# A change to a kernel

A Trainium2 kernel in raw Bass. Each change is traced through the code before it is run; then its result is given, and at the end why.

## The inputs

From the reference program:

~~~python
kernel_name = 'mk_flamingo_gated_d2_seqx_r8_b286d2'
~~~

The reference program's inputs, by name, type and shape:

~~~text
x: float32 [4, 256, 128]
ctx_512: float32 [4, 512, 64]
g_xattn: float32 [2]
g_ffn: float32 [2]
L0_xattn_Wk: float32 [128, 128]
L0_xattn_bk: float32 [128]
L0_xattn_Wq: float32 [128, 128]
L0_xattn_bq: float32 [128]
L0_xattn_Wv: float32 [128, 128]
L0_xattn_bv: float32 [128]
L0_xattn_Wck: float32 [64, 128]
L0_xattn_bck: float32 [128]
L0_xattn_Wcq: float32 [128, 128]
L0_xattn_bcq: float32 [128]
L0_xattn_Wcv: float32 [64, 128]
L0_xattn_bcv: float32 [128]
L0_xattn_Wp: float32 [128, 128]
L0_xattn_bp: float32 [128]
L0_ffn_gate_w: float32 [8, 128]
L0_ffn_wi_gate: float32 [8, 512, 128]
L0_ffn_wi_up: float32 [8, 512, 128]
L0_ffn_wo: float32 [8, 128, 512]
L1_xattn_Wq: float32 [128, 128]
L1_xattn_bq: float32 [128]
L1_xattn_Wk: float32 [64, 128]
L1_xattn_bk: float32 [128]
L1_xattn_Wv: float32 [64, 128]
L1_xattn_bv: float32 [128]
L1_ffn_Wg: float32 [8, 128]
L1_ffn_bg: float32 [8]
L1_ffn_w1: float32 [8, 256, 128]
L1_ffn_w2: float32 [8, 128, 128]
~~~

## The kernel

This version passes the check below. Parts that the changes do not touch are left out, as marked.

~~~python
from contextlib import ExitStack
import concourse.bass as bass
from concourse import mybir
F32 = mybir.dt.float32
BF16 = mybir.dt.bfloat16
U32 = mybir.dt.uint32
ALU = mybir.AluOpType
ACT = mybir.ActivationFunctionType
AX = mybir.AxisListType
P = 128
BANK = 512
EPS = 1e-5
# ... lines 13 to 17 left out
def flamingo_gated_kernel(nc, a, out):
    B, S, D = a["x"].shape
# ... lines 20 to 23 left out
    NT = B * S // P
    QT = S // P
    NC = B * SC // P
    CT = SC // P
    TOK = B * S
    E = a["L0_ffn_gate_w"].shape[0]
# ... lines 30 to 47 left out
    with ctx:
        def sb(name, shape, dt=F32):
            return ctx.enter_context(nc.sbuf_tensor(name, shape, dt))
        def sem(name):
            return ctx.enter_context(nc.semaphore(name))
        x_sb = sb("x_sb", [P, NT, D])
# ... lines 54 to 74 left out
        tanh_g = sb("tanh_g", [P, 4])
# ... lines 76 to 92 left out
        h_t = sb("h_t", [P, TOK])
# ... lines 94 to 101 left out
        N_P_PARTS = P_BATCHES * 3 * XW // (2 * BANK)
        N_P_MORE = NPT - 2 * (2 * XW // BANK) - N_P_PARTS
        p_more = sb("p_more", [P, N_P_MORE * BANK])
        p_slots = [x.rearrange("p (s n) -> p s n", n=BANK)[:, i, :]
                   for x, m in ((qk[:, :, :].rearrange("p s n -> p (s n)"), 2 * XW // BANK),
                                (qk_r[:, :, :].rearrange("p s n -> p (s n)"), 2 * XW // BANK),
                                (p_more[:, :], N_P_MORE),
                                (parts[:, 0:P_BATCHES].rearrange("p b c n -> p (b c n)")[:, 0:N_P_PARTS * 2 * BANK]
                                 .bitcast(F32), N_P_PARTS)) for i in range(m)]
        ot_sb = sb("ot_sb", [P, BANK])
# ... lines 112 to 118 left out
        y_sb, y_t = h_sb, h_t
        x1_sb = sb("x1_sb", [P, NT, D])
        c_sb = x1_sb[:, :, :].rearrange("p t (u d) -> p (t u) d", d=DC)
# ... lines 122 to 130 left out
        comb = sb("comb", [P, NT, E])
        def q_place(first, n):
            return qcat[:, :].rearrange("p a b n -> p (a b n)").bitcast(F32)[:, first:first + n]
        def k_place(slot, first, n):
            return kcat[:, slot].rearrange("p b n -> p (b n)").bitcast(F32)[:, first:first + n]
# ... lines 136 to 156 left out
        back_at = sb("back_at", [P, E, 3], U32)
        spare = parts[:, :, :, :].rearrange("p b c n -> p (b c n)").bitcast(F32)
        xs = spare[:, 0:E * 3 * (D + 1)].rearrange("p (e t d) -> p e t d", e=E, t=3)
        raw1_f = spare[:, E * 3 * (D + 1):E * 3 * (D + 1) + N_SPARE * EW]
        def raw_f(e):
            return k_place(e // 2, e % 2 * EW, EW) if e < E - N_SPARE else raw1_f[:, (e - E + N_SPARE) * EW:(e - E + N_SPARE + 1) * EW]
        def w_t_f(e):
            return k_place(3, e * EW, EW) if e < 2 else raw_f(e - 2)
        raw = [raw_f(e).rearrange("p (m n d) -> p m n d", m=3, n=NF0) for e in range(E)]
        w_t = [w_t_f(e).rearrange("p (m f) -> p m f", m=3) for e in range(E)]
        hh = q_place(0, 2 * NF0 * SLOTS).rearrange("p (s f k) -> p s f k", s=2, f=NF0)
        hh1 = q_place(0, 2 * BANK).rearrange("p (s k) -> p s k", s=2)
        xs_t = p_more[:, 0:2 * SLOTS].rearrange("p (s k) -> p s k", s=2)
        AFTER_HH = 2 * NF0 * SLOTS
        eo = q_place(AFTER_HH, 2 * 3 * D).rearrange("p (s t d) -> p s t d", s=2, t=3)
        got = sb("got", [P, 2, NT, D])
# ... lines 173 to 179 stand in the diff
        w1_t = k_place(0, 0, E * 3 * P).rearrange("p (e m f) -> p e m f", e=E, m=3)
        p1 = qk[:, :, 0:SC]
        p1_t = qk_r[:, :, 0:SC]
        s1_nmax = sb("s1_nmax", [P, NT])
        s1_sum = sb("s1_sum", [P, NT])
        s1_rec = sb("s1_rec", [P, NT])
        psum = ctx.enter_context(nc.psum_tensor("psum", [P, 8 * BANK], F32))
        def bank(i, n=1):
            return psum[:, i * BANK:(i + n) * BANK]
        in_x = [sem(f"in_x{i}") for i in range(2)]
        in_ctx = [sem(f"in_ctx{i}") for i in range(2)]
        in_wck = sem("in_wck")
        in_wq = sem("in_wq")
        in_w = sem("in_w")
        wide_in = sem("wide_in")
        in_late = sem("in_late")
# ... lines 196 to 214 left out
        split_in = sem("split_in")
        mrow_in = [sem(f"mrow_in{n}") for n in range(2 * B)]
        s2_full = sem("s2_full")
        p_in = sem("p_in")
        masked = sem("masked")
        pv_done = sem("pv_done")
        ot_in = sem("ot_in")
        o_full = sem("o_full")
        o_clear = sem("o_clear")
        y_tail = sem("y_tail")
        rec_in = sem("rec_in")
        y_in = sem("y_in")
        xb_in = sem("xb_in")
        yt_full = sem("yt_full")
        yt_in = sem("yt_in")
        gw_in = sem("gw_in")
# ... lines 231 to 237 stand in the diff
        lg_full = [sem(f"lg_full{i}") for i in range(2)]
        gap_in = [sem(f"gap_in{i}") for i in range(2)]
        e_gap_in = [sem(f"e_gap_in{i}") for i in range(2)]
        pick_in = sem("pick_in")
        zeroed = sem("zeroed")
        put_in = sem("put_in")
        back_in = sem("back_in")
        put_out = sem("put_out")
        xs_in = [sem(f"xs_in{e}") for e in range(E)]
        xt_full = sem("xt_full")
        xt_in = sem("xt_in")
        eo_out = [sem(f"eo_out{i}") for i in range(2)]
        got_in = [[sem(f"got_in{s}{k}") for k in range(2)] for s in range(2)]
        count_full = sem("count_full")
        raw_in = [sem(f"raw_in{e}") for e in range(E)]
        raw1_in = sem("raw1_in")
        tr_full = [sem(f"tr_full{i}") for i in range(2)]
        wt_in = [sem(f"wt_in{i}") for i in range(2)]
        gu_full = [sem(f"gu_full{i}") for i in range(2)]
        sg_in = [sem(f"sg_in{i}") for i in range(2)]
        hh_in = [sem(f"hh_in{i}") for i in range(2)]
        dn_full = [sem(f"dn_full{i}") for i in range(2)]
        dn_taken = [sem(f"dn_taken{i}") for i in range(2)]
# ... lines 261 to 270 left out
        stored = sem("stored")
# ... lines 272 to 276 left out
            def link(ins):
                count[0] += 1
                ins.then_inc(s, 1)
                eng.wait_ge(s, count[0])
# ... lines 281 to 316 left out
        turn_at = {u[1]: i for i, u in enumerate(pass1) if u[0] == "turn"}
        turn_at[NPART - 1] = len(pass1)
        split_after = {b: max(i for i, u in enumerate(pass1) if u[0] != "turn" and u[1] == b)
# ... lines 320 to 328 left out
        NHT = TOK // BANK
        TPH = BANK // P
# ... lines 331 to 340 left out
        TAKE_AT = 9
        N_ZERO = 2
        FAR = 1.0e6
        N_CONSTS = 13
        DOWN_AFTER = 1
        KV1_BANK = [2, 3, 4, 5] * 2
        N_IN_LATE = 10
        N_IN_WCK, N_IN_WQ, N_IN_W = 2, 6, 7
        UNITS1 = [(s, e) for s in range(NHT) for e in range(E)]
        CHOOSE_AFTER, WEIGH_AFTER = 2, 3
        HALF_AFTER = 1
        DN_BANK = [6, 7, 1, 0]
        W_BANK = [4, 5]
        HT_BANK, Q1_BANK = [0, 7], [4, 6]
        W1_BANK = [0, 1, 0, 1, 0, 5, 6, 5]
        LAST_DOWN = [6, 7, 1]
# ... lines 357 to 362 stand in the diff
        COUNT_BANK = [0, 7]
        GW_AT = 2 * P
        RSTD_AFTER, RSTD_PUT = 3 * H + 2 * QUAD - 1, 8
        def every(cat, b, r):
            return cat[r:P:GROUP, b]
        def lay_out_q(b):
            for r in range(NPROD):
                yield every(qcat, b, r), parts[:, b, Q_PART[r], 0:QW]
        def lay_out_k(b, first, end):
            for r in range(NPROD):
                yield every(kcat, b, r)[:, :, first:end], parts[:, b, K_PART[r], QW + first:QW + end]
        SPLIT_DVE = 2
        SPLIT_POOL = 1
        def wait_laid(eng, b):
            eng.wait_ge(cat_in[b], 16 * 2 * NPROD)
            if b == 0:
# ... lines 379 to 402 left out
        def _(sp):
            x_in, c_in = a["x"].rearrange("b (t p) d -> p (b t) d", p=P), a["ctx_512"].rearrange("b (t p) d -> p (b t) d", p=P)
            sp.dma_start(x_sb[:, 0:QT, :], x_in[:, 0:QT, :]).then_inc(in_x[0], 16)
            sp.dma_start(c_sb[:, 0:CT, :], c_in[:, 0:CT, :]).then_inc(in_ctx[0], 16)
            for w, name in ((w_q, "Wq"), (w_cq, "Wcq"), (w_k, "Wk")):
                sp.dma_start(w[:, :], a["L0_xattn_" + name]).then_inc(in_wq, 16)
            sp.dma_start(x_sb[:, QT:NT, :], x_in[:, QT:NT, :]).then_inc(in_x[1], 16)
            sp.dma_start(c_sb[:, CT:NC, :], c_in[:, CT:NC, :]).then_inc(in_ctx[1], 16)
            def pad(b):
                for r in (M_ROW, M_ROW + 1):
                    sp.dma_start(every(kcat, b, r), ones_b[:, :]).then_inc(pad_in[b], 16)
                    sp.dma_start(every(qcat, b, r), zeros[:, 0:QW // 2].bitcast(BF16)).then_inc(pad_in[b], 16)
            def lay_out_batch(b):
                sp.wait_ge(parts_in, b + 1)
                for q, k in zip(lay_out_q(b), lay_out_k(b, 0, KW)):
                    for dst, src in (q, k):
                        sp.dma_start(dst, src).then_inc(cat_in[b], 16)
            sp.wait_ge(zero_in, 2)
            pad(0)
            sp.wait_ge(early_in, 1)
            for dst, src in lay_out_k(0, S, KW):
                sp.dma_start(dst, src).then_inc(cat_in[0], 16)
            sp.wait_ge(early_in, 2)
            for dst, src in lay_out_q(0):
                sp.dma_start(dst, src).then_inc(cat_in[0], 16)
            sp.wait_ge(parts_in, 1)
            for dst, src in lay_out_k(0, 0, S):
                sp.dma_start(dst, src).then_inc(self_in, 16)
            count = [0]
            def load(dst, src):
                sp.dma_start(dst, src).then_inc(in_late, 16)
# ... lines 434 to 445 left out
            def load_experts(b):
                if b < 3:
                    sp.wait_ge(s2_full, 3 * H * (b + 1))
                for e in (2 * b, 2 * b + 1):
                    for m, w in enumerate(expert_weights(e)):
                        sp.dma_start(raw[e][:, m, :, :], w).then_inc(raw_in[e], 16)
# ... lines 452 to 455 left out
            for n in range(NPART):
                sp.wait_ge(s1_free, turn_at[n] + 1)
                for par in range(PAR):
# ... lines 459 to 461 left out
                    if n % 2 == 0 and par == 0:
                        sp.wait_ge(pad_in[n // 2], 16 * 4)
                    sp.dma_start(dst[:, PP * (n % 2):PP * (n % 2 + 1), :],
# ... lines 465 to 471 left out
                if n in (2, 3):
                    for rows, w in zero_rows[n - 2:n - 1]:
                        n_each = rows.shape[0] * rows.shape[1] // P // w
                        sp.dma_start(rows.rearrange("r d -> (r d)").rearrange("(p m w) -> p m w", p=P, w=w),
# ... lines 476 to 479 left out
            sp.wait_ge(pv_done, NG)
            load_experts(3)
            sp.wait_ge(put_out, 16 * 2 * NT)
            for e in range(E):
                first = e * SLOTS
                sp.dma_start(xs[:, e, 0:2, :], rows_in[first:first + 2 * P, :].rearrange("(p t) d -> p t d", t=2))\
                    .then_inc(xs_in[e], 16)
                sp.dma_start(xs[0:ST_ROWS[2], e, 2, :], rows_in[first + 2 * P:first + SLOTS, :]).then_inc(xs_in[e], 16)
            w1 = a["L1_ffn_w1"].rearrange("e (m p) d -> m p e d", m=2)
            raw1_of = [w1[0], w1[1], a["L1_ffn_w2"].rearrange("e d f -> d e f")]
            sp.wait_ge(tr_full[0], 3 * E)
            for m in range(3):
                sp.dma_start(raw1[:, :, m, :], raw1_of[m]).then_inc(raw1_in, 16)
            for i in range(2):
                sp.wait_ge(eo_out[i], 16 * 3 * (E // 2))
            back = rows_back.rearrange("(k t p) d -> k p t d", k=2, p=P)
            for s in range(NHT):
                half = slice(s * TPH, (s + 1) * TPH)
# ... lines 498 to 507 stand in the diff
            made = [0]
            def const(ins):
                made[0] += 1
                ins.then_inc(consts, 1)
                pool.wait_ge(consts, made[0])
            link(pool.memset(ident[:, :], 0.0))
            const(pool.affine_select(out=ident[:, :], in_=ident[:, :], pattern=[[-1, P]], compare_op=ALU.not_equal,
                                     fill=1.0, base=0, channel_multiplier=1))
            const(pool.memset(half_neg[:, :], -0.5))
            const(pool.memset(c_t[DC:DC + 1, 0:SC], 1.0))
            pool.memset(ones_b[:, :], 1.0).then_inc(zero_in, 1)
            def rstd_group(i, first, end):
                tiles = slice(first, end)
                pool.wait_ge(stats_in[i], end)
                link(pool.tensor_scalar(ln_rstd[:, tiles], ln_mv[:, tiles, 1], EPS, None, ALU.add))
                pool.tensor_tensor(ln_rstd[:, tiles], ln_rstd[:, tiles], half_neg[:, tiles],
# ... lines 524 to 548 left out
            link(pool.tensor_scalar(rank_off[:, :], rank_off[:, :], CAPACITY - 0.5, float(TOK), ALU.is_ge, ALU.mult))
            const(pool.tensor_scalar(rank_off[:, :], rank_off[:, :], -1.0, None, ALU.add))
# ... lines 551 to 562 left out
            def normalise(n):
                pool.wait_ge(rec_in, n + 1)
                link(pool.tensor_tensor(o_n[:, n % 2].rearrange("p k h d -> p (k h) d"),
                                        o_sb[:, n % 2].rearrange("p k h d -> p (k h) d")[:, :, 0:HD],
                                        o_rec[:, n % 2].rearrange("p k h -> p (k h)").unsqueeze(2)
                                        .to_broadcast([P, 2 * QT * QUAD, HD]), ALU.mult))
                b, at = n // (H // QUAD), n % (H // QUAD) * QUAD * HD
                pool.tensor_tensor(y_sb[:, QT * b:QT * (b + 1), at:at + QUAD * HD],
                                   o_n[:, n % 2, 0:QT].rearrange("p t h d -> p t (h d)"),
                                   o_n[:, n % 2, QT:2 * QT].rearrange("p t h d -> p t (h d)"),
                                   ALU.add).then_inc(y_in, 1)
            def add_bias():
                pool.wait_ge(in_late, 16 * N_IN_LATE)
                pool.wait_ge(tanh_in, 1)
                link(pool.tensor_tensor(b_p[:, :], b_p[:, :], bp_v[:, :], ALU.add))
                link(pool.tensor_scalar(bp_g[:, :], b_p[:, :], tanh_g[:, 0:1], None, ALU.mult))
                pool.tensor_tensor(x1_sb[:, :, :], x_sb[:, :, :], bp_g[:, :].unsqueeze(1).to_broadcast([P, NT, D]),
                                   ALU.add).then_inc(xb_in, 1)
            def split_max(n):
                pool.wait_ge(s1_free, split_after[n] + 1)
                whole = nmax[:, n % 2].rearrange("p t r q k -> p (t r) (q k)")
                part = [nmax_p[:, n % 2, :, i, :] for i in range(3)]
                link(pool.tensor_copy(part[0], whole))
                link(pool.tensor_tensor(nmax_r[:, :, :], whole, part[0], ALU.subtract))
# ... lines 587 to 621 left out
            for e in range(E):
                pool.wait_ge(dn_taken[0], e + 1)
                for t in range(NST):
                    if e == E - 1 and t > 0:
                        pool.wait_ge(dn_taken[0], E + t)
# ... lines 627 to 634 left out
        def _(act):
# ... lines 636 to 649 left out
            for j, (kind, i) in enumerate(jobs):
# ... lines 651 to 671 left out
                if kind == "ct":
                    act.activation(c_t[0:DC, i * BANK:(i + 1) * BANK], src[0:DC, :], ACT.Copy).then_inc(job_act, 1)
                elif kind == "xt":
                    act.activation(h_t[:, i * S:(i + 1) * S], src[:, 0:S], ACT.Copy).then_inc(job_act, 1)
# ... lines 676 to 700 left out
            act.activation(tanh_g[:, :], gates[:, :], ACT.Tanh).then_inc(tanh_in, 1)
# ... lines 702 to 708 left out
            for i in range(N_P_PARTS):
                for n in range(i * 2 * BANK // (3 * XW), ((i + 1) * 2 * BANK - 1) // (3 * XW) + 1):
# ... lines 711 to 718 left out
            for u in range(3 * NHEAD):
                head, w = 2 * (u // 6) + u % 2, (S + P if u % 6 < 2 else BANK)
# ... lines 721 to 732 left out
            def take_ht(i):
                act.wait_ge(ht_full[i], 1)
                act.activation(h_t[:, 0:BANK], bank(0), ACT.Copy).then_inc(ht_act[i], 1)
# ... lines 736 to 744 left out
            def routed_experts():
                def take_down(e):
                    act.wait_ge(dn_full[0], e + 1)
                    if e >= 2:
                        act.wait_ge(eo_out[e % 2], 48 * (e // 2))
                    act.activation(eo[:, e % 2, 0:2], bank(6)[:, 0:2 * D].rearrange("p (t d) -> p t d", t=2), ACT.Copy)
                    for side in range(2):
                        ins = act.activation(eo[0:HALF, e % 2, 2, side * HALF:(side + 1) * HALF],
                                             bank(6)[side * HALF:(side + 1) * HALF, 2 * D:2 * D + HALF], ACT.Copy)
                    ins.then_inc(dn_taken[0], 1)
                for e in range(E):
                    for f in range(NF0):
                        i = NF0 * e + f
                        act.wait_ge(gu_full[0], i + 1)
                        if i >= 2:
                            act.wait_ge(hh_in[0], i - 1)
                        act.activation(sg[:, i % 2, 0:SLOTS], bank(2 + 2 * (i % 2))[:, 0:SLOTS],
                                       ACT.Silu).then_inc(sg_in[0], 1)
                        if f == DOWN_AFTER and e > 0:
                            take_down(e - 1)
                act.wait_ge(eo_out[(E - 1) % 2], 48 * ((E - 1) // 2))
                for t in range(NST - 1):
                    act.wait_ge(dn_full[0], E + t)
                    act.activation(eo[:, (E - 1) % 2, t], down_bank(E - 1, t)[:, t * D:(t + 1) * D],
                                   ACT.Copy).then_inc(dn_taken[0], 1)
                act.wait_ge(dn_full[0], E + 2)
                for side in range(2):
                    ins = act.activation(eo[0:HALF, (E - 1) % 2, 2, side * HALF:(side + 1) * HALF],
                                         down_bank(E - 1, 2)[side * HALF:(side + 1) * HALF, 2 * D:2 * D + HALF], ACT.Copy)
                ins.then_inc(dn_taken[0], 1)
            def dense_experts():
# ... lines 776 to 785 stand in the diff
                if n == WEIGH_AT:
                    weigh(0)
                take_weights(n // 3, n % 3)
            routed_experts()
            for j in range(2 * B):
                act.wait_ge(kv1_full, j + 1)
                src = bank(KV1_BANK[j])
                if j < B:
                    act.activation(k1_t[:, j * BANK:(j + 1) * BANK], src, ACT.Copy).then_inc(kv1_act, 1)
                else:
                    dst = v1[:, CT * (j - B):CT * (j - B + 1), :]
                    act.activation(dst, src.rearrange("p (t d) -> p t d", t=CT), ACT.Copy).then_inc(kv1_act, 1)
            act.activation(table[:, :], half_neg[:, 0:1], ACT.Exp)
            def take_weights1(e):
                act.wait_ge(tr_full[1], e + 1)
                act.activation(w1_t[:, e], bank(W1_BANK[e])[:, 0:3 * P].rearrange("p (m f) -> p m f", m=3),
                               ACT.Copy).then_inc(wt_in[1], 1)
            for e in range(E - 3):
                take_weights1(e)
            def take_rows(s):
                act.wait_ge(ht_full[2], s + 1)
                act.activation(h_t[:, s * BANK:(s + 1) * BANK], bank(HT_BANK[s]), ACT.Copy).then_inc(ht_act[2], 1)
# ... lines 808 to 828 left out
        def _(dve):
# ... lines 830 to 834 left out
            def halves(s):
                return range(s * TPH, (s + 1) * TPH)
            def statistics(i, s, x):
                tiles = range(*groups_of(i)[s])
                for t in tiles:
                    ins = dve.bn_stats(ln_stats[:, t, :], x[:, t, :])
                link(ins)
                for t in tiles:
                    dve.bn_aggr(ln_mv[:, t, :], ln_stats[:, t, :]).then_inc(stats_in[i], 1)
            def normalise(i, s, x):
                dve.wait_ge(rstd_in[i], s + 1)
                for t in range(*groups_of(i)[s]):
                    dve.tensor_scalar(h_sb[:, t, :], x[:, t, :], ln_mv[:, t, 0:1], ln_rstd[:, t:t + 1],
                                      ALU.subtract, ALU.mult).then_inc(h_in[i], 1)
            dve.memset(zeros[:, :], 0.0).then_inc(zero_in, 1)
            dve.wait_ge(in_x[0], 16)
            statistics(0, 0, x_sb)
            dve.wait_ge(in_wck, 16 * N_IN_WCK)
            permute(w_perm[0:DC + 1, 3, :], w_ck)
            normalise(0, 0, x_sb)
# ... lines 855 to 858 left out
            statistics(0, 1, x_sb)
            def split(b, first, end, last):
                cols = slice(first, end)
                link(dve.tensor_copy(parts[:, b, 0, cols], qk[:, b, cols]))
                ins = dve.tensor_tensor(qk_r[:, b, cols], qk[:, b, cols], parts[:, b, 0, cols], ALU.subtract)
                if last:
# ... lines 865 to 868 left out
                link(dve.tensor_copy(parts[:, b, 1, cols], qk_r[:, b, cols]))
                ins = dve.tensor_tensor(parts[:, b, 2, cols], qk_r[:, b, cols], parts[:, b, 1, cols], ALU.subtract)
                ins.then_inc(parts_in if last else early_in, 1)
            dve.wait_ge(job_act, taken_count(job_at("ck", 0)))
            split(0, QW + S, XW, False)
            statistics(0, 2, x_sb)
            normalise(0, 1, x_sb)
            dve.wait_ge(job_act, taken_count(job_at("q", 0)))
            split(0, 0, QW, False)
            normalise(0, 2, x_sb)
# ... lines 879 to 884 left out
            def split_max(n):
                dve.wait_ge(s1_free, split_after[n] + 1)
                whole = nmax[:, n % 2].rearrange("p t r q k -> p (t r) (q k)")
                part = [nmax_p[:, n % 2, :, i, :] for i in range(3)]
                link(dve.tensor_copy(part[0], whole))
                link(dve.tensor_tensor(nmax_r[:, :, :], whole, part[0], ALU.subtract))
# ... lines 891 to 905 left out
            for i, u in enumerate(pass1):
# ... lines 907 to 929 left out
            def divide_last(n):
# ... lines 931 to 934 left out
                link(dve.tensor_tensor(o_n[:, n % 2], turned[:, :, :, 0:HD],
                                       o_rec[:, n % 2].unsqueeze(3).to_broadcast([P, 2 * QT, QUAD, HD]), ALU.mult))
                b, at = n // (H // QUAD), n % (H // QUAD) * QUAD * HD
                dve.tensor_tensor(y_sb[:, QT * b:QT * (b + 1), at:at + QUAD * HD],
                                  o_n[:, n % 2, 0:QT].rearrange("p t h d -> p t (h d)"),
                                  o_n[:, n % 2, QT:2 * QT].rearrange("p t h d -> p t (h d)"),
                                  ALU.add).then_inc(y_tail, 1)
# ... lines 942 to 945 left out
            def add_projected(number, place, at, first, end):
                rows = x1_sb[:, first:end, :].rearrange("p t d -> p (t d)")
                dve.wait_ge(proj_full, number)
                dve.scalar_tensor_tensor(out=rows, in0=bank(place)[:, at:at + (end - first) * P], scalar=tanh_g[:, 0:1], in1=rows,
                                         op0=ALU.mult, op1=ALU.add).then_inc(x1_in, 1)
            def take_ht(i):
                dve.wait_ge(ht_full[i], 2)
                dve.tensor_copy(h_t[:, BANK:TOK], bank(1)).then_inc(ht_dve[i], 1)
            def choose(layer, group=0, first=0, end=NT):
                tiles, n = slice(first, end), end - first
                dve.wait_ge(lg_full[layer], group + 1)
                src = bank(LG_BANK[layer][group])[:, first * E:end * E].rearrange("p (t e) -> p t e", t=n)
                if layer == 0:
                    link(dve.tensor_copy(lg[:, tiles, :], src))
                else:
                    link(dve.tensor_tensor(lg[:, tiles, :], src, b_g[:, :].unsqueeze(1).to_broadcast([P, n, E]), ALU.add))
# ... lines 962 to 964 left out
                dve.tensor_tensor(gap[:, tiles], top[:, tiles, 1], top[:, tiles, 0], ALU.subtract).then_inc(gap_in[layer], 1)
                for t in range(first, end):
                    ins = dve.max_index(top_i[:, t, :], top[:, t, :], lg[:, t, :])
                link(ins)
                link(dve.tensor_copy(top_f[:, :, tiles], top_i[:, tiles, 0:2].rearrange("p t k -> p k t")))
                link(dve.tensor_tensor(pick[:, :, tiles, :],
                                       iota_e[:, :].unsqueeze(1).unsqueeze(1).to_broadcast([P, 2, n, E]),
                                       top_f[:, :, tiles].unsqueeze(3).to_broadcast([P, 2, n, E]), ALU.is_equal))
                if layer == 0:
                    dve.tensor_copy(pick_b[:, :, tiles, :], pick[:, :, tiles, :]).then_inc(pick_in, 1)
            def weigh(layer):
                dve.wait_ge(e_gap_in[layer], 1)
                link(dve.tensor_scalar(w_top[:, 1, :], e_gap[:, :], 1.0, None, ALU.add))
                link(dve.reciprocal(w_top[:, 0, :], w_top[:, 1, :]))
                link(dve.tensor_tensor(w_top[:, 1, :], w_top[:, 0, :], e_gap[:, :], ALU.mult))
            def combine():
                link(dve.tensor_tensor(pick[:, :, :, :].rearrange("p k t e -> p (k t) e"),
                                       pick[:, :, :, :].rearrange("p k t e -> p (k t) e"),
# ... lines 983 to 988 stand in the diff
                n = end - first
                def of(x):
                    return x[:, :, first:end]
                link(dve.scalar_tensor_tensor(out=of(slot_base), in0=of(top_f), scalar=float(SLOTS),
                                              in1=of(slot_base), op0=ALU.mult, op1=ALU.add))
                dve.wait_ge(count_full, group + 1)
                link(dve.tensor_tensor(chosen[:, :, first:end, :],
                                       bank(COUNT_BANK[group])[:, 0:2 * n * E].rearrange("p (k t e) -> p k t e", k=2, t=n),
                                       pick[:, :, first:end, :], ALU.mult))
                link(dve.tensor_reduce(of(cnt), chosen[:, :, first:end, :], AX.X, ALU.add))
                dve.tensor_scalar(of(valid), of(cnt), float(CAPACITY) + 0.5, None, ALU.is_le)
                link(dve.tensor_tensor(of(slot), of(slot_base), of(cnt), ALU.add))
                link(dve.scalar_tensor_tensor(out=of(put_f), in0=of(valid), scalar=-FAR, in1=of(slot),
                                              op0=ALU.mult, op1=ALU.add))
                link(dve.tensor_scalar(of(put_f), of(put_f), FAR, None, ALU.add))
                dve.tensor_copy(of(put_at), of(put_f)).then_inc(put_in, 1)
            def weigh_routed():
                weigh(0)
                link(dve.tensor_tensor(flat(w_top), flat(w_top), flat(valid), ALU.mult))
                link(dve.tensor_scalar(flat(w_top), flat(w_top), tanh_g[:, 2:3], None, ALU.mult))
            def ways_back():
                for e in range(E):
                    dve.wait_ge(xs_in[e], 16 * 2)
                for rows, tiles in ((slice(0, P), slice(0, 2)), (slice(0, ST_ROWS[2]), slice(2, NST))):
                    number = xs[rows, :, tiles, D]
                    f, n = back_f[rows, :, tiles], tiles.stop - tiles.start
                    link(dve.tensor_scalar(f, number, 0.0, FAR, ALU.is_equal, ALU.mult))
                    link(dve.tensor_tensor(f, f, number, ALU.add))
                    link(dve.tensor_tensor(f, f, rank_off[rows, tiles].unsqueeze(1)
                                           .to_broadcast([rows.stop, E, n]), ALU.add))
                    dve.tensor_copy(back_at[rows, :, tiles], f).then_inc(back_in, 1)
            def routed_experts():
# ... lines 1021 to 1024 left out
                for e in range(E):
                    for f in range(NF0):
                        i = NF0 * e + f
                        dve.wait_ge(sg_in[0], i + 1)
                        if f == 0 and e >= 2:
                            dve.wait_ge(dn_full[0], e - 1)
                        dve.tensor_tensor(hh[:, e % 2, f, 0:SLOTS], bank(3 + 2 * (i % 2))[:, 0:SLOTS],
                                          sg[:, i % 2, 0:SLOTS], ALU.mult).then_inc(hh_in[0], 1)
                        if f == 2 and e + 1 < E:
                            take_rows(e + 1)
                    if e == 0:
                        ways_back()
                for s in range(NHT):
                    dve.wait_ge(got_in[s][0], 16)
                    for t in halves(s):
                        ins = dve.scalar_tensor_tensor(out=x_sb[:, t, :], in0=got[:, 0, t, :],
                                                       scalar=w_top[:, 0, t:t + 1], in1=x1_sb[:, t, :],
                                                       op0=ALU.mult, op1=ALU.add)
                    link(ins)
                    dve.wait_ge(got_in[s][1], 16)
                    for t in halves(s):
                        ins = dve.scalar_tensor_tensor(out=x_sb[:, t, :], in0=got[:, 1, t, :],
                                                       scalar=w_top[:, 1, t:t + 1], in1=x_sb[:, t, :],
                                                       op0=ALU.mult, op1=ALU.add)
                    link(ins)
                    if s == 1:
# ... lines 1051 to 1084 stand in the diff
                        take_ht(3)
                    if i == CHOOSE_AFTER:
                        choose(1)
                    if i == WEIGH_AFTER:
                        weigh(1)
# ... lines 1090 to 1096 stand in the diff
            dve.wait_ge(s1_full, len(pass1) + 1)
            take_turned(NPART - 1, bank(0))
            divide_last(TAIL)
            take_rows_turned(y_t, yt_full, yt_in, ((1, 0, 0, 0, 4), (2, 1, 0, 4, EARLY)))
            dve.tensor_copy(gw_t[:, :, :], bank(1)[:, GW_AT:GW_AT + 2 * E].rearrange("p (l e) -> p l e", l=2))
            dve.tensor_copy(b1_col[:, :], bank(1)[:, GW_AT + 2 * E:GW_AT + 2 * E + 1]).then_inc(gw_in, 1)
            dve.wait_ge(xb_in, 1)
            take_values(TAIL + 1)
            add_projected(1, 0, 0, 0, 4)
            add_projected(2, 1, 2 * P, 4, EARLY)
            dve.wait_ge(x1_in, 2)
            statistics(1, 0, x1_sb)
            divide_last(TAIL + 1)
            normalise(1, 0, x1_sb)
            take_values(TAIL + 2)
            take_rows_turned(h_t, ht_full[1], ht_dve[1], ((1, 0, 0, 0, 4), (2, 1, 0, 4, EARLY)))
# ... lines 1113 to 1122 left out
            statistics(1, 1, x1_sb)
            normalise(1, 1, x1_sb)
            take_rows_turned(h_t, ht_full[1], ht_dve[1], ((3, 0, 0, EARLY, NT),))
# ... lines 1126 to 1132 left out
            def add_values(t):
                dve.wait_ge(o1_full, t + 1)
                dve.scalar_tensor_tensor(out=x1_sb[:, t, :], in0=bank(4 + t % 2)[:, 0:D], scalar=s1_rec[:, t:t + 1],
                                         in1=x_sb[:, t, :], op0=ALU.mult, op1=ALU.add).then_inc(x3_in, 1)
                if t % TPH == TPH - 1:
                    dve.wait_ge(x3_in, t + 1)
                    statistics(3, t // TPH, x1_sb)
            max1(0)
            normalise(2, 1, x_sb)
            for t in range(NT):
# ... lines 1143 to 1149 left out
                link(dve.tensor_tensor(s1_rec[:, t:t + 1], s1_rec[:, t:t + 1], tanh_g[:, 1:2], ALU.mult))
                if t >= 1:
                    add_values(t - 1)
                if t == NT - 2:
                    normalise(3, 0, x1_sb)
# ... lines 1155 to 1157 left out
        def _(pe):
            pe.wait_ge(consts, 1)
            def project(j):
                kind, i = jobs[j]
                before = [n for n in range(j) if job_bank[n] == job_bank[j]]
                if before:
                    wait_taken(pe, before[-1])
# ... lines 1165 to 1176 left out
                elif kind == "q":
                    wait_taken(pe, job_at("xt", i))
                    for c in range(2):
                        ins = pe.matmul(dst[:, c * S:(c + 1) * S], w_perm[:, c, :],
                                        h_t[:, i * S:(i + 1) * S], start=True, stop=True)
                elif kind == "k":
                    ins = pe.matmul(dst[:, 0:S], w_perm[:, 2, :],
                                    h_t[:, i * S:(i + 1) * S], start=True, stop=True)
# ... lines 1185 to 1191 left out
                elif kind == "v":
                    if i == 0:
                        pe.wait_ge(in_w, 16 * N_IN_W)
                    for t in range(QT):
                        tok = (QT * i + t) * P
                        ins = pe.matmul(dst[:, t * P:(t + 1) * P], h_t[:, tok:tok + P], w_v[:, :],
# ... lines 1198 to 1216 left out
            def pass1_unit(i):
# ... lines 1218 to 1232 left out
                if kind != "cross":
                    w = BANK // heads
                    for turn in range(2):
                        for n in range(heads):
                            for par in range(PAR):
                                rows = slice(64 * par, 64 * par + 64)
                                shift = slice(64 * (1 + par - turn), 64 * (1 + par - turn) + P)
# ... lines 1240 to 1242 left out
                for n in range(heads):
                    for par in range(PAR):
                        half = slice(64 * par, 64 * par + 64)
                        q, k = qcat[half, b, heads * g + n], kcat[half, b, heads * g + n]
# ... lines 1247 to 1256 left out
            def scores2(step):
# ... lines 1258 to 1264 left out
                for c in range(2):
                    for par in range(PAR):
                        half = slice(64 * par, 64 * par + 64)
                        dst, q, k = s2_bank(s2_place[2 * step + par]), qcat[half, b, g], kcat[half, b, g]
# ... lines 1269 to 1278 left out
            def values(n, r, heads=range(QUAD)):
# ... lines 1280 to 1291 left out
                for j in heads:
# ... lines 1293 to 1295 left out
                    if r < 2:
                        p = p[:, (0 if r == 0 else S):(S if r == 0 else S + P)]
                        cols, v = slice(r * P, S), QT * b + r
                    else:
                        c = r - 2
                        p = p[:, (c % 2) * S:(c % 2 + 1) * S]
                        cols, v = slice(S, 2 * S), NT + CT * b + c
                    ins = pe.matmul(bank(o_bank(n))[32 * j:32 * j + HA, cols], v_aug[:, v, h, :], p,
# ... lines 1304 to 1351 left out
            def route_rows(taken, place, first, end):
                pe.wait_ge(ht_dve[1], taken)
                for t in range(first, end):
                    ins = pe.matmul(bank(place)[:, t * E:(t + 1) * E], h_t[:, t * P:(t + 1) * P], gw_t[:, 0, :],
# ... lines 1356 to 1428 left out
            def transpose_half(i, s):
                for t in range(TPH):
                    pe.wait_ge(h_in[i], s * TPH + t + 1)
                    ins = pe.transpose(bank(s)[:, t * P:(t + 1) * P], h_sb[:, s * TPH + t, :], ident[:, :])
                ins.then_inc(ht_full[i], 1)
            def router():
                for t in range(NT):
                    pe.wait_ge((ht_act if t < TPH else ht_dve)[3], 1)
                    ins = pe.matmul(bank(LG_BANK[1][0])[:, t * E:(t + 1) * E], h_t[:, t * P:(t + 1) * P], gw_t[:, 1, :],
                                    start=True, stop=True)
                ins.then_inc(lg_full[1], 1)
            def routed_experts():
# ... lines 1441 to 1448 left out
                def go_down(e):
                    pe.wait_ge(wt_in[0], 3 * (e + 1))
                    pe.wait_ge(hh_in[0], NF0 * (e + 1))
                    if e > 0:
                        pe.wait_ge(dn_taken[0], e)
                    last = e == E - 1
                    for t in range(NST - 1):
                        for f in range(NF0):
                            ins = pe.matmul(down_bank(e, t)[:, t * D:(t + 1) * D], hh[:, e % 2, f, t * P:(t + 1) * P],
                                            w_t[e][:, 2, f * P:(f + 1) * P], start=(f == 0), stop=(f == NF0 - 1))
                        if last:
                            ins.then_inc(dn_full[0], 1)
                    for f in range(NF0):
                        for side in range(2):
                            first = f * P + side * HALF
                            ins = pe.matmul(down_bank(e, 2)[side * HALF:(side + 1) * HALF, 2 * D:2 * D + HALF],
                                            hh[:, e % 2, f, 2 * P:SLOTS], w_t[e][:, 2, first:first + HALF],
                                            start=(f == 0), stop=(f == NF0 - 1), skip_group_check=True)
                    ins.then_inc(dn_full[0], 1)
                transpose_rows(0)
                for e in range(E):
                    for f in range(NF0):
# ... lines 1471 to 1476 left out
                        if i >= 2:
                            pe.wait_ge(hh_in[0], i - 1)
# ... lines 1479 to 1481 left out
                        ins.then_inc(gu_full[0], 1)
                        if f == DOWN_AFTER and e > 0:
                            go_down(e - 1)
                        if f == 2 and e + 1 < E:
                            transpose_rows(e + 1)
                go_down(E - 1)
            def dense_experts():
                transpose_half(3, 0)
                def go_down(n):
                    s, e = UNITS1[n]
                    pe.wait_ge(hh_in[1], n + 1)
                    if n >= 4:
                        pe.wait_ge(dn_taken[1], n - 3)
                    for t in range(TPH):
                        ins = pe.matmul(bank(DN_BANK[n % 4])[:, t * P:(t + 1) * P], hh1[:, n % 2, t * P:(t + 1) * P],
                                        w1_t[:, e, 2, :], start=True, stop=True)
                    ins.then_inc(dn_full[1], 1)
                for i, (s, e) in enumerate(UNITS1):
                    if e == 0:
                        pe.wait_ge([ht_act, ht_dve][s][3], 1)
                    if i == 1:
# ... lines 1503 to 1512 stand in the diff
                    elif i == HALF_AFTER + 1:
                        for n in range(i):
# ... lines 1515 to 1521 stand in the diff
            turn_weights(3)
            count_rows(1, EARLY, NT)
            turn_weights(3 * E - turned[0])
            routed_experts()
            def context(j):
                if j >= 4:
                    pe.wait_ge(kv1_act, j - 3)
                dst = bank(KV1_BANK[j])
                if j < B:
                    ins = pe.matmul(dst, w1_k[:, :], c_t[:, j * SC:(j + 1) * SC], start=True, stop=True)
                else:
                    for c in range(CT):
                        tok = (CT * (j - B) + c) * P
                        ins = pe.matmul(dst[:, c * P:(c + 1) * P], c_t[:, tok:tok + P], w1_v[:, :],
                                        start=True, stop=True)
                ins.then_inc(kv1_full, 1)
# ... lines 1538 to 1541 left out
            pe.wait_ge(dn_taken[0], E + 2)
# ... lines 1543 to 1552 left out
            def turn_half(s):
                for t in range(TPH):
                    pe.wait_ge(h_in[2], s * TPH + t + 1)
                    ins = pe.transpose(bank(HT_BANK[s])[:, t * P:(t + 1) * P], h_sb[:, s * TPH + t, :], ident[:, :])
                ins.then_inc(ht_full[2], 1)
            def queries1(s):
# ... lines 1559 to 1561 left out
                pe.matmul(bank(Q1_BANK[s]), w1_q[:, :], h_t[:, s * BANK:(s + 1) * BANK],
# ... lines 1563 to 1569 left out
            def scores1(t):
                pe.wait_ge(q1_act, t // TPH + 1)
# ... lines 1572 to 1574 left out
                pe.matmul(bank(t % 2), q1_t[:, t // TPH, t % TPH * P:(t % TPH + 1) * P], k1_t[:, b * SC:(b + 1) * SC],
# ... lines 1576 to 1625 left out
~~~

## The check

Each version is built for the chip and then run in the instruction-level simulator with its race detector on. The run must end, and the outputs must be finite and agree with the reference within bounds. A version can fail by a data race, a semaphore race, a deadlock, NaN or inf, wrong values, a read of memory that it has not written, or a refusal by the build. The simulator fills memory that was never written with NaN and refuses most reads of bytes that still belong to an earlier tile. The race detector takes semaphore waits and drains, with what follows from them, as order. Queue order serves between TensorE's matmuls and transposes, except in the row-tile case below; on another engine it does not order a compute instruction's write after an earlier compute instruction's read, whatever the distance. It also counts as data races, when nothing orders them, two engines on one PSUM bank and 32-partition quadrant, reads included; two matmuls from different row tiles of one tiling mode into one bank and quadrant; and two Pool instructions in which different Q7 cores both read or both write the same 16 partitions, the cores being counted from each operand's start partition. A wait on an engine's compute instruction covers its earlier compute instructions. Most reads of SBUF or PSUM bytes last written under another tensor's name are refused, padding included.

## Change 1, to the kernel above

~~~diff
--- before.py
+++ after.py
@@ -173,7 +173,6 @@
         bv_wide = got[:, 0, 0, :]
         k1_t = q_place(AFTER_HH + 6 * D, NC * P)
         sg = qk_r[:, :, SC:SC + BANK]
-        acc = k_place(3, 0, NT * D).rearrange("p (t d) -> p t d", t=NT)
         v1 = q_place(AFTER_HH + 6 * D + NC * P, NC * D).rearrange("p (t d) -> p t d", t=NC)
         q1_t = qk[:, :, SC:SC + BANK]
         raw1 = raw1_f.rearrange("p (e m d) -> p e m d", e=E, m=3)
@@ -231,7 +230,6 @@
         proj_full = sem("proj_full")
         x1_in = sem("x1_in")
         x3_in = sem("x3_in")
-        x4_in = sem("x4_in")
         ht_full = [sem(f"ht_full{i}") for i in range(4)]
         ht_act = [sem(f"ht_act{i}") for i in range(4)]
         ht_dve = [sem(f"ht_dve{i}") for i in range(4)]
@@ -357,6 +355,10 @@
         def down_bank(e, t):
             return bank(LAST_DOWN[t] if e == E - 1 else 6)
         WEIGH_AT = 12
+        def parts_of(i):
+            if i < len(UNITS1) - 1:
+                return [slice(0, BANK)]
+            return [slice(0, BANK // 2), slice(BANK // 2, BANK)]
         def taken_after(i):
             return 0 if i < WEIGH_AFTER else min(i, 2 * (i - WEIGH_AFTER) + 1)
         LG_BANK = [(1, 3), (0,)]
@@ -498,10 +500,10 @@
                 for k in range(2):
                     sp.dma_start(got[:, k, half, :], back[k, :, half, :]).then_inc(got_in[s][k], 16)
             out_v = out.rearrange("b (t p) d -> p (b t) d", p=P)
-            for s in range(NHT):
-                sp.wait_ge(x4_in, s + 1)
-                sp.dma_start(out_v[:, s * TPH:(s + 1) * TPH, :], x_sb[:, s * TPH:(s + 1) * TPH, :]).then_inc(stored, 16)
-            sp.wait_ge(stored, 16 * NHT)
+            for n, tiles in ((E, slice(0, TPH)), (2 * E, slice(TPH, TPH + 2)), (2 * E + 1, slice(TPH + 2, NT))):
+                sp.wait_ge(dn_taken[1], n)
+                sp.dma_start(out_v[:, tiles, :], x_sb[:, tiles, :]).then_inc(stored, 16)
+            sp.wait_ge(stored, 16 * 3)
         @block.gpsimd
         def _(pool):
             link = linker(pool, pool_step)
@@ -776,10 +778,11 @@
                 take_ht(3)
                 act.activation(table[:, :], half_neg[:, 0:1], ACT.Silu)
                 for i in range(len(UNITS1)):
-                    act.wait_ge(gu_full[1], i + 1)
                     if i >= 2:
                         act.wait_ge(hh_in[1], i - 1)
-                    act.activation(sg[:, i % 2, :], bank(2 + 2 * (i % 2)), ACT.Silu).then_inc(sg_in[1], 1)
+                    for c, cols in enumerate(parts_of(i)):
+                        act.wait_ge(gu_full[1], i + c + 1)
+                        act.activation(sg[:, i % 2, cols], bank(2 + 2 * (i % 2))[:, cols], ACT.Silu).then_inc(sg_in[1], 1)
                     if i == WEIGH_AFTER:
                         weigh(1)
             for n in range(3 * E):
@@ -983,6 +986,8 @@
                                        w_top[:, :, :].rearrange("p k t -> p (k t)").unsqueeze(2)
                                        .to_broadcast([P, 2 * NT, E]), ALU.mult))
                 link(dve.tensor_tensor(comb[:, :, :], pick[:, 0, :, :], pick[:, 1, :, :], ALU.add))
+                flat_comb = comb[:, :, :].rearrange("p t e -> p (t e)")
+                link(dve.tensor_scalar(flat_comb, flat_comb, tanh_g[:, 3:4], None, ALU.mult))
             def flat(x):
                 return x[:, :, :].rearrange("p k t -> p (k t)")
             def route(group, first, end):
@@ -1051,34 +1056,27 @@
                         normalise(2, 0, x_sb)
                     statistics(2, s, x_sb)
             def dense_experts():
+                def take_tiles(n, first, end):
+                    s, e = UNITS1[n]
+                    for t in range(first, end):
+                        src, dst = bank(DN_BANK[n % 4])[:, t * P:(t + 1) * P], x_sb[:, s * TPH + t, :]
+                        before = x1_sb[:, s * TPH + t, :] if e == 0 else dst
+                        ins = dve.scalar_tensor_tensor(out=dst, in0=src, scalar=comb[:, s * TPH + t, e:e + 1],
+                                                       in1=before, op0=ALU.mult, op1=ALU.add)
+                    return ins
                 def take_down(n):
-                    s, e = UNITS1[n]
                     dve.wait_ge(dn_full[1], n + 1)
-                    if e > 0:
+                    if n % E > 0:
                         dve.wait_ge(dn_taken[1], n)
-                    for t in range(TPH):
-                        src, dst = bank(DN_BANK[n % 4])[:, t * P:(t + 1) * P], acc[:, s * TPH + t, :]
-                        weight = comb[:, s * TPH + t, e:e + 1]
-                        if e == 0:
-                            ins = dve.tensor_scalar(dst, src, weight, None, ALU.mult)
-                        else:
-                            ins = dve.scalar_tensor_tensor(out=dst, in0=src, scalar=weight, in1=dst,
-                                                           op0=ALU.mult, op1=ALU.add)
-                    ins.then_inc(dn_taken[1], 1)
-                    if e == E - 1:
-                        dve.wait_ge(dn_taken[1], n + 1)
-                        half = slice(s * TPH, (s + 1) * TPH)
-                        whole = "p t d -> p (t d)"
-                        dve.scalar_tensor_tensor(out=x_sb[:, half, :].rearrange(whole),
-                                                 in0=acc[:, half, :].rearrange(whole), scalar=tanh_g[:, 3:4],
-                                                 in1=x1_sb[:, half, :].rearrange(whole),
-                                                 op0=ALU.mult, op1=ALU.add).then_inc(x4_in, 1)
+                    take_tiles(n, 0, TPH).then_inc(dn_taken[1], 1)
+                last = len(UNITS1) - 1
                 for i in range(len(UNITS1)):
-                    dve.wait_ge(sg_in[1], i + 1)
                     if i >= 2:
                         dve.wait_ge(dn_full[1], i - 1)
-                    dve.tensor_tensor(hh1[:, i % 2, :], bank(3 + 2 * (i % 2)), sg[:, i % 2, :],
-                                      ALU.mult).then_inc(hh_in[1], 1)
+                    for c, cols in enumerate(parts_of(i)):
+                        dve.wait_ge(sg_in[1], i + c + 1)
+                        dve.tensor_tensor(hh1[:, i % 2, cols], bank(3 + 2 * (i % 2))[:, cols], sg[:, i % 2, cols],
+                                          ALU.mult).then_inc(hh_in[1], 1)
                     if i == HALF_AFTER - 1:
                         normalise(3, 1, x1_sb)
                     if i == HALF_AFTER:
@@ -1090,7 +1088,10 @@
                         combine()
                     for n in range(taken_after(i - 1), taken_after(i)):
                         take_down(n)
-                take_down(len(UNITS1) - 1)
+                dve.wait_ge(dn_taken[1], last)
+                for c in range(2):
+                    dve.wait_ge(dn_full[1], last + c + 1)
+                    take_tiles(last, 2 * c, 2 * c + 2).then_inc(dn_taken[1], 1)
             dve.wait_ge(s1_free, len(pass1))
             dve.memset(bank(O_BANKS[1]), 0.0).then_inc(o_clear, 1)
             take_values(TAIL)
@@ -1503,10 +1504,12 @@
                         pe.wait_ge(x3_in, NT)
                     if i >= 2:
                         pe.wait_ge(hh_in[1], i - 1)
-                    for m in range(2):
-                        ins = pe.matmul(bank(2 + 2 * (i % 2) + m), w1_t[:, e, m, :],
-                                        h_t[:, s * BANK:(s + 1) * BANK], start=True, stop=True)
-                    ins.then_inc(gu_full[1], 1)
+                    for cols in parts_of(i):
+                        of_half = h_t[:, s * BANK:(s + 1) * BANK][:, cols]
+                        for m in range(2):
+                            ins = pe.matmul(bank(2 + 2 * (i % 2) + m)[:, cols], w1_t[:, e, m, :], of_half,
+                                            start=True, stop=True)
+                        ins.then_inc(gu_full[1], 1)
                     if i == HALF_AFTER:
                         transpose_half(3, 1)
                         router()
@@ -1515,7 +1518,14 @@
                             go_down(n)
                     elif i > HALF_AFTER + 1:
                         go_down(i - 1)
-                go_down(len(UNITS1) - 1)
+                last = len(UNITS1) - 1
+                pe.wait_ge(dn_taken[1], last - 3)
+                for c in range(2):
+                    pe.wait_ge(hh_in[1], last + c + 1)
+                    for t in range(2 * c, 2 * c + 2):
+                        ins = pe.matmul(bank(DN_BANK[last % 4])[:, t * P:(t + 1) * P], hh1[:, last % 2, t * P:(t + 1) * P],
+                                        w1_t[:, UNITS1[last][1], 2, :], start=True, stop=True)
+                    ins.then_inc(dn_full[1], 1)
             turn_rows(h_sb, h_ready, ht_full[1], 0, EARLY, NT)
             turn_weights(1)
             route_rows(3, LG_BANK[0][1], EARLY, NT)
~~~

### Trace

1. The diff, hunk by hunk.
 - Names: `acc` (a view of kcat slot 3) and semaphore `x4_in` go.
 - `parts_of(i)` is added: one slice 0:512, or two slices 0:256 and 256:512 for the last unit.
 - SP: the output stores wait on `dn_taken[1]` at three values and store three groups of x_sb tiles.
 - ACT: Silu runs per slice, on `gu_full[1]`, `sg_in[1]` and banks 2/4.
 - DVE: `combine` scales `comb` by `tanh_g[:, 3:4]`.
 - DVE: `take_down` accumulates in x_sb starting from x1_sb; hh1 is written per slice; the last down product is taken in two pairs of tiles.
 - PE: gate and up matmuls run per slice, and the last down product comes in two pieces with `dn_full[1]` counted twice.

2. Constants. W1_BANK has 8 entries and `load_experts(3)` reaches expert 7, so E = 8. The two halves of BANK columns give NHT = 2, TPH = 4, NT = 8. UNITS1 has 16 entries and last = 15, which is (s=1, e=7). DN_BANK[15 % 4] = 0. The gate and up banks of unit 15 are 2+2*1 = 4 and 5.

3. Semaphore counts. `gu_full[1]`: units 0 to 14 give 15, and unit 15 gives 16 and 17. ACT waits `i + c + 1`: 1 at i=0, 8 at i=7, 16 and 17 at i=15. `sg_in[1]` and `hh_in[1]` run the same way; DVE waits 16 and 17, and PE waits `last + c + 1` = 16, 17. `dn_full[1]` likewise reaches 17. `dn_taken[1]` reaches 15 after unit 14, then 16 and 17. The counts agree.

4. Does the tail deadlock? `taken_after(15)` = min(15, 27) = 15, so DVE takes units up to 14 within the loop. PE runs `go_down(14)` after the gate and up matmuls of unit 15, needing `hh_in` 15 and `dn_taken` 11. Then it waits `last - 3` = 12, which covers unit 11, the previous user of bank 0. DVE writes both hh1 slices before taking n=14; n=14 needs `dn_full` 15, which needs only hh of unit 14. No cycle appears.

5. Are the values right? Previously x_sb = x1 + tanh_g[3] * sum(comb * down). Now comb carries tanh_g[3], e == 0 starts from x1_sb, and later e add onto dst. The result is equal up to rounding. `flat_comb` has the operand form [P, 64] with a [P, 1] pointer scalar, in place, with a link before and after. `combine()` is issued ahead of the `take_down` loop printed below it. tanh_g column 3 is written by the ACT Tanh over all four columns.

6. Does x_sb still have readers when unit 0 overwrites tiles 0 to 3? `add_values` reads x_sb as `in1` on DVE and increments `x3_in`; at t=7 DVE waits `x3_in` 8, and that wait also covers DVE's earlier reads of x_sb, such as `normalise(2, …)`. Later `e` values of one half wait `dn_taken[1]` n, so x_sb read-after-write is ordered. At n=8, `n % E` is 0 and no wait stands, but the tiles are 4 to 7 and are disjoint. That closes.

7. Are the stores complete? `dn_taken[1]` 8 follows unit 7 on the last tile of half 0, with the earlier tiles covered. Value 16 follows tiles 0 and 1 of the last unit (x_sb 4, 5), and 17 follows tiles 6, 7. The slices 0:4, 4:6, 6:8 match, and 16 * 3 matches the three stores.

8. Does ACT read bank 4 while PE still writes it? PE at i=15 runs, for c=0, bank(4)[:, 0:256], then bank(5)[:, 0:256] with `ins.then_inc(gu_full[1], 1)` to 16. Then, with no wait, c=1 writes bank(4)[:, 256:512] and bank(5)[:, 256:512]. ACT waits `gu_full[1]` 16 and reads `bank(4)[:, 0:256]` on all partitions. Nothing places the PE write of columns 256:512 before that read: its increment is the 17th. Nothing places it after: PE's only wait is `hh_in[1]` 14, set by unit 13. The columns are disjoint, but the bank and all four quadrants are the same. The Trainium skill's PSUM page states that TensorE writing and ScalarE reading one bank × quadrant collide even at disjoint columns, and the check counts that as a data race.

9. Is bank 5 the same? DVE waits `sg_in[1]` 16, which descends from `gu_full` 16, then reads bank(5)[:, 0:256]. The c=1 write to bank 5 is the increment to 17 and is not implied by 16. It is the same unordered pair; in time the ACT step makes an overlap less likely, but no semaphore orders it.

10. Does the last down product repeat it? PE writes bank(0)[:, 0:256] and increments `dn_full[1]` to 16. It then waits `hh_in[1]` 17, which DVE raises before it reaches `dve.wait_ge(dn_full[1], 16)`. PE then writes bank(0)[:, 256:512] with no wait on `dn_taken` 16. DVE at c=0 reads bank(0)[:, 0:256] after only `dn_full` 16. That is a third pair in one bank with no order. The routed experts' last down product, by contrast, spreads its three pieces over LAST_DOWN banks 6, 7 and 1.

11. Written bits: each half matmul uses `start=True` and `stop=True`, and no accumulation group is open in those banks, so clearing bits over the whole bank loses no data.

12. Weighing. Counts, values, stores and the x_sb reuse close. The splits inside single banks 4, 5 and 0 leave accesses by two engines unordered; the first met is the PE write of bank 4 columns 256:512 against the ACT Silu read of columns 0:256. No printed wait orders it on any schedule, and no deadlock or bad value precedes it. The forecast is a data race by PSUM bank conflict.

Verdict before the run: it fails with a data race (chance of passing: 4 in 100).

### Result

The version failed with a data race.

~~~text
PsumBankConflict: PSUM bank conflict (core 0): Activation READ(psum) and the earlier PE WRITE(psum) both use PSUM bank 4, partitions 0-31, and nothing orders them: the earlier instruction is PE instruction #2018 and engine Activation is only synchronized with PE instructions through #2017.
Prior Instruction I-5223 :  PE Matmult out=[dt.float32@psum_set+2304:[[4096, 128], [1, 256]]] in=[dt.float32@h_t_set+768:[[1024, 128], [1, 256]], dt.float32@kcat_set+2688:[[12288, 128], [1, 128]]] start_tensor_calc=True stop_tensor_calc=True tile_size=(128, 128) tile_position=(0, 0) 
Current Instruction I-1567 : ACT Activation wait:S[gu_full1]>=16 out=[dt.float32@qk_r_set+1792:[[2560, 128], [1, 256]]] in=[dt.float32@psum_set+2048:[[4096, 128], [1, 256]], 0, 1, 0] func=ActivationFunctionType.Silu  update:S[sg_in1]++1
~~~

## Trying a fix

Step 8 found this: PE #2018 is unit 15's second gate matmul, psum+2304, beside ACT's read at +2048 after `gu_full1` 16. Steps 9 and 10 name the same slip in banks 5 and 0. Each second piece needs another bank, free of its earlier reader.

~~~diff
--- before.py
+++ after.py
@@ -783,5 +783,6 @@
                     for c, cols in enumerate(parts_of(i)):
                         act.wait_ge(gu_full[1], i + c + 1)
-                        act.activation(sg[:, i % 2, cols], bank(2 + 2 * (i % 2))[:, cols], ACT.Silu).then_inc(sg_in[1], 1)
+                        act.activation(sg[:, i % 2, cols], bank(2 + 2 * ((i + c) % 2))[:, cols],
+                                       ACT.Silu).then_inc(sg_in[1], 1)
                     if i == WEIGH_AFTER:
                         weigh(1)
@@ -1057,8 +1058,8 @@
                     statistics(2, s, x_sb)
             def dense_experts():
-                def take_tiles(n, first, end):
+                def take_tiles(n, first, end, c=0):
                     s, e = UNITS1[n]
                     for t in range(first, end):
-                        src, dst = bank(DN_BANK[n % 4])[:, t * P:(t + 1) * P], x_sb[:, s * TPH + t, :]
+                        src, dst = bank(DN_BANK[(n + c) % 4])[:, t * P:(t + 1) * P], x_sb[:, s * TPH + t, :]
                         before = x1_sb[:, s * TPH + t, :] if e == 0 else dst
                         ins = dve.scalar_tensor_tensor(out=dst, in0=src, scalar=comb[:, s * TPH + t, e:e + 1],
@@ -1076,5 +1077,5 @@
                     for c, cols in enumerate(parts_of(i)):
                         dve.wait_ge(sg_in[1], i + c + 1)
-                        dve.tensor_tensor(hh1[:, i % 2, cols], bank(3 + 2 * (i % 2))[:, cols], sg[:, i % 2, cols],
+                        dve.tensor_tensor(hh1[:, i % 2, cols], bank(3 + 2 * ((i + c) % 2))[:, cols], sg[:, i % 2, cols],
                                           ALU.mult).then_inc(hh_in[1], 1)
                     if i == HALF_AFTER - 1:
@@ -1092,5 +1093,5 @@
                 for c in range(2):
                     dve.wait_ge(dn_full[1], last + c + 1)
-                    take_tiles(last, 2 * c, 2 * c + 2).then_inc(dn_taken[1], 1)
+                    take_tiles(last, 2 * c, 2 * c + 2, c).then_inc(dn_taken[1], 1)
             dve.wait_ge(s1_free, len(pass1))
             dve.memset(bank(O_BANKS[1]), 0.0).then_inc(o_clear, 1)
@@ -1505,8 +1506,10 @@
                     if i >= 2:
                         pe.wait_ge(hh_in[1], i - 1)
-                    for cols in parts_of(i):
+                    for c, cols in enumerate(parts_of(i)):
+                        if c > 0:
+                            pe.wait_ge(hh_in[1], i)
                         of_half = h_t[:, s * BANK:(s + 1) * BANK][:, cols]
                         for m in range(2):
-                            ins = pe.matmul(bank(2 + 2 * (i % 2) + m)[:, cols], w1_t[:, e, m, :], of_half,
+                            ins = pe.matmul(bank(2 + 2 * ((i + c) % 2) + m)[:, cols], w1_t[:, e, m, :], of_half,
                                             start=True, stop=True)
                         ins.then_inc(gu_full[1], 1)
@@ -1520,9 +1523,9 @@
                         go_down(i - 1)
                 last = len(UNITS1) - 1
-                pe.wait_ge(dn_taken[1], last - 3)
                 for c in range(2):
+                    pe.wait_ge(dn_taken[1], last - 3 + c)
                     pe.wait_ge(hh_in[1], last + c + 1)
                     for t in range(2 * c, 2 * c + 2):
-                        ins = pe.matmul(bank(DN_BANK[last % 4])[:, t * P:(t + 1) * P], hh1[:, last % 2, t * P:(t + 1) * P],
+                        ins = pe.matmul(bank(DN_BANK[(last + c) % 4])[:, t * P:(t + 1) * P], hh1[:, last % 2, t * P:(t + 1) * P],
                                         w1_t[:, UNITS1[last][1], 2, :], start=True, stop=True)
                     ins.then_inc(dn_full[1], 1)
~~~

The second gate and up pieces move to banks 2 and 3 behind `hh_in[1]` 15, which follows unit 14's reads by ACT and DVE. The second down piece moves to bank 6 behind `dn_taken[1]` 13. Neither wait depends on the piece it delays, so no cycle appears, and all counts stay. The remaining risk is a hidden second fault in the reuse of `x_sb` or in the stores. Chance of passing: 88 in 100.

The patched version passed the check.

The pass confirms that nothing in banks 4, 5 and 0 is left unordered and that no count or store was at fault behind it. The patch cures the fault and keeps the split. Another bank was not strictly needed: a second piece in the same bank behind a wait for its reader would be ordered too. The patch gives up an overlap: the second gate and up pieces wait for unit 14's product. The `dn_taken[1]` 13 wait adds no order, since `hh_in[1]` 17 follows that take on DVE. No hunk was tested alone, and the patched version was not run on a chip.

## Why change 1 failed

The rule is bank by quadrant, not address: it stands in the check's text and on the Trainium skill's PSUM page. Before the change one increment followed both whole-bank matmuls, so each reader waited until PE had left the bank. On a chip that page reports `PSUM_COLLISION`, status 1004, and mostly wrong data for colliding readers; an overlap is possible here, since PE goes straight on with no wait.

The trace in hindsight. Step 8 decided it, and steps 9 and 10 named two more pairs, on banks 5 and 0. The message names neither and the failing run does not show them; the patched version has neither. Its pass also bears out, in the simulator, the semaphore counts of step 3, the absence of a deadlock in step 4, the folded `tanh_g[:, 3:4]` of step 5 and the store thresholds of step 7. Step 4 has a slip in a number: `WEIGH_AFTER` is 3, so `taken_after(15)` is min(15, 25), not min(15, 27); the result, 15, is the same. Step 2's E = 8 was inferred from `W1_BANK` and `load_experts(3)`. Step 6 relied on an `add_values` call for t = 7 that likely stands in left-out lines.

To carry over. When a matmul result is split into column pieces with one increment each so that a reader can start early, check that the next piece goes to another PSUM bank or waits for the reader, and that the new bank's previous reader is covered by a wait.
